# A change to a kernel

A Trainium2 kernel in raw Bass. Each change is traced through the code before it is run; then its result is given, and at the end why.

## The inputs

From the reference program:

~~~python
kernel_name = 'mk_conv_seq_d4_conv_nhwc256_r2_772e75'
~~~

The reference program's inputs, by name, type and shape:

~~~text
x: float32 [2, 32, 32, 128]
L0_conv_qkv_w: float32 [128, 384]
L0_conv_qkv_b: float32 [384]
L0_conv_rpb: float32 [8, 13, 13]
L0_conv_proj_w: float32 [128, 128]
L0_conv_proj_b: float32 [128]
L0_conv_g1_w: float32 [128, 32]
L0_conv_g1_b: float32 [32]
L0_conv_g2_w: float32 [32, 1]
L0_conv_g2_b: float32 [1]
L0_conv_ln_g: float32 [128]
L0_conv_ln_b: float32 [128]
L1_conv_kernel: float32 [3, 3, 128]
L2_conv_Wq: float32 [128, 128]
L2_conv_bq: float32 [128]
L2_conv_Wk: float32 [128, 128]
L2_conv_bk: float32 [128]
L2_conv_Wv: float32 [128, 128]
L2_conv_bv: float32 [128]
L2_conv_gamma: float32 [1]
L3_conv_afno_w1: float32 [2, 16, 8, 64]
L3_conv_afno_b1: float32 [2, 16, 64]
L3_conv_afno_w2: float32 [2, 16, 64, 8]
L3_conv_afno_b2: float32 [2, 16, 8]
L3_conv_wq: float32 [128, 128]
L3_conv_bq: float32 [128]
L3_conv_wk: float32 [128, 128]
L3_conv_bk: float32 [128]
L3_conv_wv: float32 [128, 128]
L3_conv_bv: float32 [128]
L3_conv_lnk_g: float32 [8, 16]
L3_conv_lnk_b: float32 [8, 16]
L3_conv_lnv_g: float32 [8, 16]
L3_conv_lnv_b: float32 [8, 16]
L3_conv_wo: float32 [128, 128]
L3_conv_bo: float32 [128]
L3_conv_w_up: float32 [1024, 128]
L3_conv_b_up: float32 [1024]
L3_conv_w_down: float32 [128, 1024]
L3_conv_b_down: float32 [128]
L3_conv_n1_g: float32 [128]
L3_conv_n1_b: float32 [128]
L3_conv_n2_g: float32 [128]
L3_conv_n2_b: float32 [128]
L3_conv_n3_g: float32 [128]
L3_conv_n3_b: float32 [128]
~~~

## The kernel

This version passes the check below. Parts that the changes do not touch are left out, as marked.

~~~python
from contextlib import ExitStack
import numpy as np
import concourse.bass as bass
from concourse import mybir
F32 = mybir.dt.float32
BF16 = mybir.dt.bfloat16
F32R = mybir.dt.float32r
ALU = mybir.AluOpType
ACT = mybir.ActivationFunctionType
AXIS = mybir.AxisListType
C = 128
IMG, H, W = 2, 32, 32
TOK = H * W
T = IMG * TOK
TILE = 512
NT = T // TILE
NH, HD = 8, 16
HG = 4
NG = NH // HG
NB = IMG * NG
K = 7
NCH = TOK // 128
NEG = -float(2 ** 100)
PARTS = 3 * HD
NPAIR = NH // 2
QR, QC = 8, 16
KCOLS = QC + K // 2
K0 = (0, 5, 13, 21)
KR = (11, 14, 14, 11)
BLOCKS = ((6, 5), (5, 5, 4), (5, 5, 4), (5, 6))
VROWS = (0, 6, 5, 10, 15, 13, 18, 23, 21, 26)
VFIRST = (0, 2, 5, 8)
NV = 2 * len(VROWS)
VS = HD + 1
VB = NH * VS
TABS = ((1, 5, 14), (0, 0, 11), (3, 21, 11))
NU = IMG * (H // QR) * (W // QC) * NG
NB_AF, BS, EXPF = 16, 8, 8
PE_TAPS = (1, 3, 4, 5, 7)
DVE_TAPS = (0, 2, 6, 8)
HALF = C // 2
KX = W // 2 + 1
NF = KX * IMG * H
DH_G = 16
FF = 8 * C // 128
def window(n):
    return np.clip(np.arange(n) - K // 2, 0, n - K)
def unit(u):
    w = u % 16
    if w < 8:
        return u // 16, 1 + w // 2 % 2, w // 4, w % 2
    return u // 16, (0, 3)[w // 4 - 2], w // 2 % 2, w % 2
def table_at(rb, half):
    at = 0
    for group, rows in (((1, 2), 14), ((0,), 11), ((3,), 11)):
        n = rows * KCOLS
        if rb in group:
            return at + half * NH * n, n
        at += 2 * NH * n
TABN = 2 * NH * KCOLS * (14 + 11 + 11)
def kx_order():
    return [0, W // 2] + list(range(1, W // 2))
def shape_constants():
    c = {}
    eye = np.eye(C)
    c["ident"] = eye
    c["cen"] = eye - 1.0 / C
    c["avg"] = np.full((C, C), 1.0 / C)
    den = np.zeros((C, C))
# ... lines 70 to 90 left out
    for f in range(W):
        kx = (0, W // 2)[f] if f < 2 else f // 2
        im = f >= 2 and f % 2
        ang = 2 * np.pi * kx * k / W
        f1[:, f] = n * (-np.sin(ang) if im else np.cos(ang))
# ... lines 96 to 123 left out
def place_constants():
    at, parts, n = {}, [], 0
    for name, a in shape_constants().items():
        at[name] = (n, a.shape[1])
        parts.append(a.astype(np.float32))
        n += a.shape[1]
    return at, np.ascontiguousarray(np.concatenate(parts, axis=1))
CAT, CONSTS = place_constants()
VEC = ["bq0_0", "bq0_1", "bk0_0", "bk0_1", "pb0", "lng0", "lnb0", "g1b", "g2b"] + [f"kc{i}" for i in range(9)] + \
      [f"b{a}2_{p}" for a in "qk" for p in range(2)] + ["bn2_0", "bn2_1", "ls_q", "ls_k"] + [f"lb{a}_{p}" for a in "qk" for p in range(2)] + ["bv2", "gamma", "n1g", "n1b", "n2g", "n2b", "n3g", "n3b", "bq3", "bk3", "bv3", "bo3", "bdn",
       "lvg", "lvb"] + [f"bup{i}" for i in range(FF)] + [f"ab1_{i}" for i in range(16)] + ["ab2_0", "ab2_1", "bv0"]
VAT = {n: i for i, n in enumerate(VEC)}
# ... lines 136 to 138 left out
VI = NCH * VB + HD
# ... lines 140 to 143 left out
LOOSE = ("den", "heads", "gated", "centre", "centred", "norm")
def l2_order():
    order = []
    for n in range(2 * NB):
        for r in range(16):
            order.append(("first", n, r))
            if n and r == 1:
                order.append(("max", n - 1, 0))
            if (n, r) in L2_JOBS:
# ... lines 153 to 159 left out
    for kind, i, k in order:
        loose = kind in LOOSE or (kind, i) == ("nproj", 1)
        c += kind in ("first", "max") or not (loose or k)
        p += kind in ("first", "max")
        slot.append(-1 if loose else c)
        done.append(p)
        at[kind, i, k] = len(slot) - 1
    before = []
# ... lines 168 to 174 left out
def places(ws):
    at, n = {}, 0
    for name, w in ws:
        at[name] = (n, w)
        n += w
    return at, n
def build(nc, io):
# ... lines 182 to 185 left out
    with ctx:
        start = {}
        def sb(name, shape, dt=F32):
            start[name] = (nc.sbuf_base + 31) // 32 * 32
            return ctx.enter_context(nc.sbuf_tensor(name, shape, dt))
        def rounded(name, region, column, shape):
            return nc.alloc_sbuf_tensor_at(name, shape, F32R, offset=start[region] + 4 * column)
        sems = {}
        def sem(name):
            if name not in sems:
                sems[name] = ctx.enter_context(nc.semaphore(name))
            return sems[name]
        ps = ctx.enter_context(nc.psum_tensor("ps", [128, 8, TILE], F32))
# ... lines 199 to 220 left out
        def cc(name):
            o, n = CAT[name]
            return cst[:, o:o + n]
        def vv(name, n=1):
            return vec[:, VAT[name]:VAT[name] + n]
        def ww(t, at, name):
            o, n = at[name]
            return t[:, o:o + n]
        ident, cen, avg, dens = cc("ident"), cc("cen"), cc("avg"), cc("den")
        def table(rb, half, h):
            o, n = table_at(rb, half)
            return r_tab[:, o + h * n:o + (h + 1) * n]
        qk0 = r_stk[:, 0:8192].rearrange("p (i a g n) -> p i a g n", i=IMG, a=2, g=NG)
        vreg = (r_v, r_prt)
        def value_block(img, block, head, rows):
            o = block * VB + head * VS
            return vreg[img][0:rows, o:o + 32]
        def value2(c, head):
            o = VI * (c // NCH) + VB * (c % NCH) + VS * head
            return r_v[:, o:o + 32]
        def values2(img):
            return r_v[:, VI * img:VI * img + VB * NCH].rearrange("p (c h d) -> p c h d", c=NCH, h=NH)
        def value_dims(region, first, blocks, rows):
            return region[0:rows, VB * first:VB * (first + blocks)].rearrange("p (n d) -> p n d", d=VS)[:, :, 0:HD]
        def sums_at(region, blocks):
            return region[:, 0:VB * blocks].rearrange("p (n d) -> p n d", d=VS)[:, :, HD]
        stkr = rounded("stkr", "r_stk", 0, [C, 12288])[:, :].rearrange("p (s a e n) -> p s a e n", s=3, a=2, e=2)
        stk3r = rounded("stk3r", "r_tab", 0, [C, 4096])[:, :].rearrange("p (a e n) -> p a e n", a=2, e=2)
        def stack(b):
            return stkr[:, b] if b < 3 else stk3r
# ... lines 251 to 253 left out
        NK = 14 * KCOLS
# ... lines 255 to 258 left out
        def piece(region, column):
            return region[:, column:column + TILE]
        def rec(layer, i):
            return piece(r_stk, 8192 + TILE * (i % 4) if i < 4 or layer == 3 else 4096 + TILE * (i - 4))
        def og(i):
            return oraw[:, 2 * (i // 4) + i % 2, tile(i // 2 % 2)]
# ... lines 265 to 269 left out
        def sqs(k, t):
            if k == 0:
                return piece(r_v, 1024 * t) if t < 2 else piece(r_tab, W3N + TILE * (t - 2))
            return piece(r_p, TILE * t)
        def rss(k, t):
            return sqs(0, t) if k == 0 else piece(r_p, 2048 + TILE * t)
        def t1s(k, t):
            if k == 0:
                return piece(r_v, 1024 * t + TILE) if t < 2 else piece(r_tab, W3N + TILE * t)
            return piece(r_p, 4096 + TILE * t)
        sq1, t1b = r_tab[:, W3N:W3N + 1024], r_tab[:, W3N + 1024:W3N + 2048]
        def cen_bank(k, t):
            return 4 + t
        def var_bank(k, t):
            return t
        def den_bank(layer, i):
            return 7 if layer == 3 and i < 4 else i if layer == 4 else (4, 5, 6, 7)[i - 4]
        tmp = r_prt[:, 0:2048].rearrange("p (t n) -> p t n", n=TILE)
        x3n = r_o[:, 0:2048]
# ... lines 289 to 298 left out
        FT = 384
# ... lines 300 to 316 left out
        HRING, GRING, LAG = 8, 4, 4
# ... lines 318 to 324 left out
        def tile(t):
            return slice(t * TILE, (t + 1) * TILE)
        def up_item(e):
            return e // 4, 2 * (e % 2) + e // 2 % 2
        def up_slot(t, p):
            return 4 * t + p // 2 + 2 * (p % 2)
        def up_bias(half, e):
            t, p = up_item(e)
            return vv(f"ab1_{8 * half + 4 * t + p}")
        def mm(out, lhsT, rhs, start=True, stop=True, **kw):
            return nc.tensor.matmul(out, lhsT, rhs, start=start, stop=stop, **kw)
        nblk, fa, acn = [0], [0], [0]
        for u in range(NU):
            nb = len(BLOCKS[unit(u)[1]])
            nblk.append(nblk[-1] + nb)
# ... lines 340 to 343 left out
        DEN, BC, HB, CEN, VAR = {20: 0, 22: 1, 24: 2, 26: 3}, {21: 0, 23: 1, 31: 2, 33: 3}, {25: 0, 28: 1}, {27: 0, 30: 1}, {29: 0, 32: 1}
        NB2 = 2 * NB
        order, slot, taken, at, before = l2_order()
        conv_end = len(PE_TAPS) - 1
        def l2_bank(u):
            tail = u - NCH * HG * (NB2 - 1)
            return 4 + u % 3 if tail < 0 else tail % 7
# ... lines 351 to 356 left out
            def load_table(rb, half, first, heads):
                o, n = table_at(rb, half)
                cols = slice(o + first * n, o + (first + heads) * n)
                sp.dma_start(r_tab[:, cols], io["tab"][:, cols]).then_inc(sem(f"in_tab{rb}{half}{first // HG}"), 16)
# ... lines 361 to 390 left out
        def _(pe):
            def project2(j, bank):
                pr, a = j // 2, 1 - j % 2
                o = W2A[("wq2", "wk2")[a]][0] + C * pr
                for t in range(2):
                    last = mm(ps[:, bank + t, :], w2[:, o:o + C], x2[:, tile(t)])
                last.then_inc(sem("pj2"), 1)
            def natural2(b, t, bank):
                o = W2A["wn2"][0] + C * (b % NG)
                mm(ps[:, bank + t, :], w2[:, o:o + C], x2[:, tile(2 * (b // NG) + t)]).then_inc(sem("np2"), 1)
            def values_2(img, part, bank):
                for c in range(4 * part, 4 * part + 4):
                    o = TOK * img + 128 * c
                    last = mm(ps[:, bank + c // 4, 128 * (c % 4):128 * (c % 4) + 128], x2[:, o:o + 128], ww(w2, W2A, "wv2"))
                last.then_inc(sem("v"), 1)
            def project0(img, n, bank):
                g, t, a = n // 4, n // 2 % 2, n % 2
                w = ww(w0, W0A, ("wq", "wk")[a])[:, C * g:C * (g + 1)]
                mm(ps[:, bank, :], w, xt[:, tile(2 * img + t)]).then_inc(sem("qk0"), 1)
            def values0(img, j, bank):
                if j == 0:
                    pe.wait_ge(sem("xwin"), 2 * img + 2)
                for i in range(4):
                    block_ = 4 * j + i
                    o = KCOLS * (H * (block_ // 10) + VROWS[block_ % 10])
                    last = mm(ps[0:6 * KCOLS, bank, C * i:C * (i + 1)], xwin[:, o:o + 6 * KCOLS], ww(w0, W0A, "wv"))
                last.then_inc(sem("v0"), 1)
            def denominator(layer, i):
                t, g = i // 2, i % 2
                mm(ps[:, den_bank(layer, i), :], dens, oraw[:, 2 * (t // 2) + g, tile(t % 2)]).then_inc(sem("den"), 1)
            def heads(layer, t, wa, wb):
                pe.wait_ge(sem("og"), 2 * t + 2)
                mm(ps[:, t, :], wa, og(2 * t), stop=False)
                mm(ps[:, t, :], wb, og(2 * t + 1), start=False).then_inc(sem("hb"), 1)
            def centre(k, t, src, ready):
                pe.wait_ge(sem(ready), t + 1)
                mm(ps[:, cen_bank(k, t), :], cen, src(t)).then_inc(sem("cen"), 1)
            def variance(k, t):
                pe.wait_ge(sem("sq"), NT * k + t + 1)
                mm(ps[:, var_bank(k, t), :], avg, sqs(k, t)).then_inc(sem("var"), 1)
            def norm(k, src, ready):
                for t in range(NT):
                    centre(k, t, src, ready)
                    if t:
                        variance(k, t - 1)
                variance(k, NT - 1)
# ... lines 437 to 479 left out
            def l0_job(s):
# ... lines 481 to 521 left out
                elif s in BC:
# ... lines 523 to 526 left out
                    elif t == 2:
                        pe.wait_ge(sem("cenb"), 2)
                        pe.wait_ge(sem("sq"), 2)
                    else:
                        pe.wait_ge(sem("lv"), 2)
                    mm(ps[:, 7, :], ones[32 * t:32 * t + 1, :], gz[32 * t:32 * t + 1, :]).then_inc(sem("gb"), 1)
                elif s in HB:
# ... lines 534 to 536 left out
                    if t:
                        pe.wait_ge(sem("cenb"), 1)
                    mm(ps[:, 7, :], pwg[0], og(2 * t), stop=False)
                    mm(ps[:, 7, :], pwg[1], og(2 * t + 1), start=False).then_inc(sem("hb"), 1)
                elif s in CEN:
                    t = CEN[s]
                    pe.wait_ge(sem("y0"), t + 1)
                    if t == 0:
                        pe.wait_ge(sem("lnd"), 4)
                    else:
                        pe.wait_ge(sem("lv"), 1)
                    mm(ps[:, 7, :], cen, ysum[:, t, :]).then_inc(sem("cen"), 1)
                elif s in VAR:
                    t = VAR[s]
                    pe.wait_ge(sem("sq"), t + 1)
# ... lines 552 to 571 left out
            pe.wait_ge(sem("vones"), 4)
            for s in range(1, NU + 2):
                if s <= NU:
                    l0_turn(s - 1, 0)
                    l0_turn(s - 1, 1)
                if s > 1:
                    l0_values(s - 2)
                if s <= NU and len(BLOCKS[unit(s - 1)[1]]) == 3:
                    l0_turn(s - 1, 2)
                if s + 1 < NU:
                    l0_scores(s + 1)
                l0_job(s)
            pe.wait_ge(sem("tt0"), HG * NU)
            pe.wait_ge(sem("ptA"), fa[NU])
            pe.wait_ge(sem("ptD"), NU)
            pe.wait_ge(sem("acc0"), acn[-1])
            pe.wait_ge(sem("sig"), NT)
            pe.wait_ge(sem("kd"), 9)
            def tap(t, k, bank):
                i = PE_TAPS[k]
                r0 = 16 * (t % 2) + i // 3
                return mm(ps[:, bank, :], kd[:, i, :], pad[:, t // 2, r0:r0 + 16, i % 3:i % 3 + W], start=k == 0, stop=k == conv_end)
# ... lines 594 to 623 left out
            def l2_first(n, r, bank):
                b, qh, pr, qt, kh = n // 2, n % 2, r // 8, r // 2 % 4, r % 2
                if r % 8 == 0:
                    if b:
                        pe.wait_ge(sem(f"stk2_{b}"), 24 * 16)
                    else:
                        pe.wait_ge(sem("sp2"), 2 * pr + 2)
                q0 = qh * TILE + 128 * qt
                for e in range(2):
                    rows = slice(64 * e, 64 * e + PARTS)
                    last = mm(ps[:, bank + e, :], stack(b)[rows, 0, pr, q0:q0 + 128], stack(b)[rows, 1, pr, tile(kh)])
                last.then_inc(sem("s1_2"), 1)
            def l2_turn(n, bank):
                pe.wait_ge(sem("zmax"), n + 1)
                for pr in range(2):
                    for qt in range(4):
                        o = C * (4 * pr + qt)
                        last = nc.tensor.transpose(ps[:, bank + pr, C * qt:C * (qt + 1)], zmax[:, o:o + C], ident)
                last.then_inc(sem("s1_2"), 1)
            def l2_entry(e):
                kind, i, k = order[e]
                bank = 2 * (slot[e] % 2)
                if slot[e] >= 0 and (k == 0 or kind in ("first", "max")):
                    slot_free(slot[e])
                if kind == "first":
# ... lines 649 to 666 left out
                elif kind == "centre":
                    pe.wait_ge(sem("xb"), 1)
                    pe.wait_ge(sem("y0"), 4)
                    mm(ps[:, 4 + k, :], cen, ysum[:, 2 + k, :]).then_inc(sem("cen"), 1)
                elif kind == "variance":
                    pe.wait_ge(sem("sq"), 4)
# ... lines 673 to 682 left out
            def l2_second(u):
# ... lines 684 to 687 left out
                if u == 0:
                    pe.wait_ge(sem("cenb"), 4)
                tail = u - NCH * HG * (NB2 - 1)
                if tail >= 0:
# ... lines 692 to 714 left out
            for u in range(32 * NB2):
# ... lines 716 to 718 left out
                l2_second(u)
                if u % 4 == 3 and u > 4:
                    l2_values(u // 4 - 1)
            l2_values(NB2 * NCH - 1)
# ... lines 723 to 767 left out
            def af_up(q):
                half, (o, n) = q // 3, ftiles[q % 3]
                for e in range(8):
                    cnt = 8 * q + e
                    t, p = up_item(e)
                    rows = slice(HALF * (p // 2), HALF * (p // 2) + HALF)
                    if cnt >= 6:
                        pe.wait_ge(sem("ahA" if cnt % 2 == 0 else "ahD"), (cnt - 6) // 2 + 1)
                    mm(ps[:, cnt % 6, 0:n], aw1[rows, half, t, p, :], sf[half][rows, o:o + n])\
                        .then_inc(sem("au"), 1)
            def af_down(q):
                half, (o, n) = q // 3, ftiles[q % 3]
                pe.wait_ge(sem("ahA"), 4 * (q + 1))
                pe.wait_ge(sem("ahD"), 4 * (q + 1))
                if q > 1:
                    pe.wait_ge(sem("tsh"), q - 1)
                for t in range(2):
                    for p in range(4):
                        last = mm(ps[32 * p:32 * p + 32, 6 + q % 2, 0:n], aw2[:, half, t, p, :],
                                  hid[:, q % 2, up_slot(t, p), 0:n], start=t == 0, stop=t == 1)
                last.then_inc(sem("ad"), 1)
# ... lines 789 to 829 left out
            norm(2, lambda t: x4[:, tile(t)], "x4_ready")
            pe.wait_ge(sem("lnout"), 2 * NT + NT)
            for a, name in enumerate(("wk3", "wv3")):
                mm(ps[:, 0, 128 * a:128 * a + 128], ww(r_tab, W3A, name), cc("cenhead"))
            pe.wait_ge(sem("cbs"), 2)
            mm(ps[:, 1, 0:256], ones[:, :], cbs).then_inc(sem("gw"), 1)
            for j in range(8):
                if j == 0:
                    pe.wait_ge(sem("gw_ev"), 2)
                for i in range(2):
                    tk = 2 * j + i
                    last = mm(ps[:, j, 256 * i:256 * i + 256], h5[:, 128 * tk:128 * tk + 128], cw)
                last.then_inc(sem("gk"), 1)
            pe.wait_ge(sem("kc_ones"), 1)
            pe.wait_ge(sem("kc"), 8)
            for img in range(IMG):
                for i in range(8):
                    pe.wait_ge(sem("kn"), 4 * img + i // 2 + 1)
                    tk = 8 * img + i
                    mm(ps[:, 3 * img, 0:C + 1], kc[:, tk, 1, 0:C], kc[:, tk, 0, :], start=i == 0, stop=i == 7)
                pe.wait_ge(sem("ksum"), img + 1)
                mm(ps[:, 3 * img + 2, 0:128], ones[:, :], ksum[:, img, :]).then_inc(sem("kv"), 1)
            for img in range(IMG):
                pe.wait_ge(sem("kvt"), img + 1)
                mm(ps[:, 6, 128 * img:128 * img + 128], kvt[:, img, :], ww(r_tab, W3A, "wo3")).then_inc(sem("kw"), 1)
                pe.wait_ge(sem("kw_ev"), img + 1)
                mm(ps[:, 7, 128 * img:128 * img + 128], ww(r_tab, W3A, "wq3"), kws[:, img, :])
                mm(ps[:, 7, 256 + img:257 + img], kws[:, img, :], vv("bq3")).then_inc(sem("km"), 1)
                pe.wait_ge(sem("km_ev"), 2 * img + 2)
            for t in range(NT):
                if t == 0:
                    pe.wait_ge(sem("kvt"), IMG)
                mm(ps[:, t, :], ms[:, t // 2, :], h5[:, tile(t)]).then_inc(sem("att"), 1)
            norm(3, lambda t: xt[:, tile(t)], "x6_ready")
            def three(out, w, x, start, stop):
                mm(out, w[0], x[0], start=start, stop=False)
                mm(out, w[0], x[1], start=False, stop=False)
                return mm(out, w[1], x[0], start=False, stop=stop)
            def up(cnt):
                t, m = cnt // FF, cnt % FF
                if cnt > 5:
                    pe.wait_ge(sem("gelu"), cnt - 5)
                s_ = slice(128 * m, 128 * m + 128)
                three(ps[:, cnt % 6, :], (whi[:, s_], wlo[:, s_]), (x7hi[:, tile(t)], x7lo[:, tile(t)]), True, True)\
                    .then_inc(sem("up"), 1)
            def down(cnt):
                t, m = cnt // FF, cnt % FF
                pe.wait_ge(sem("hidlo"), cnt + 1)
                if t > 1 and m == 0:
                    pe.wait_ge(sem("y_ready"), t - 1)
                s_ = slice(1024 + 128 * m, 1024 + 128 * m + 128)
                three(ps[:, 6 + t % 2, :], (whi[:, s_], wlo[:, s_]), (hidhi[:, cnt % HRING, :], hidlo[:, cnt % HRING, :]), m == 0, m == FF - 1)\
                    .then_inc(sem("down"), 1)
            pe.wait_ge(sem("wsplit"), 2)
            for cnt in range(FF * NT + LAG):
                if cnt < FF * NT:
                    if cnt % FF == 0:
                        pe.wait_ge(sem("x7lo"), cnt // FF + 1)
                    up(cnt)
                if cnt >= LAG:
                    down(cnt - LAG)
        @block.scalar
        def _(act):
            def normalise(layer, items):
                for i in range(items[0], items[-1] + 2):
                    if i <= items[-1]:
                        act.wait_ge(sem("den"), 2 * NT * (layer - 3) + i + 1)
                        nc.scalar.activation(rec(layer, i), ps[:, den_bank(layer, i), :], ACT.Ln).then_inc(sem("lnd"), 1)
                    if i > items[0]:
                        act.wait_ge(sem("lnd"), 2 * NT * (layer - 3) + i)
                        nc.scalar.activation(rec(layer, i - 1), rec(layer, i - 1), ACT.Exp, scale=-1.0).then_inc(sem("rec"), 1)
            def square(k, t):
                act.wait_ge(sem("cen"), NT * k + t + 1)
                nc.scalar.activation(sqs(k, t), ps[:, cen_bank(k, t), :], ACT.Square).then_inc(sem("sq"), 1)
            def deviation(k, t):
                act.wait_ge(sem("var"), NT * k + t + 1)
                nc.scalar.activation(rss(k, t), ps[:, var_bank(k, t), :], ACT.Ln, bias=eps).then_inc(sem("lv"), 1)
                act.wait_ge(sem("lv"), NT * k + t + 1)
                nc.scalar.activation(rss(k, t), rss(k, t), ACT.Exp, scale=-0.5).then_inc(sem("rs"), 1)
            def norm(k, tiles=range(NT)):
                for t in range(tiles[0], tiles[-1] + 2):
                    if t <= tiles[-1]:
                        square(k, t)
                    if t > tiles[0]:
                        deviation(k, t - 1)
            logexp = "natural_log_exp_and_others"
            nc.scalar.preload_act_table_set(logexp)
            act.wait_ge(sem("in_vec"), 16)
            def keys0(img, n, bank):
                g, t = n // 4, n // 2 % 2
                act.wait_ge(sem("qk0"), 8 * img + n + 1)
                nc.scalar.activation(qk0[:, img, 1, g, tile(t)], ps[:, bank, :], ACT.Identity, bias=vv(f"bk0_{g}")).then_inc(sem("kev"), 1)
            def values0(img, j, bank):
                act.wait_ge(sem("v0"), 5 * img + j + 1)
                nc.scalar.activation(value_dims(vreg[img], 4 * j, 4, 6 * KCOLS),
                                     ps[0:6 * KCOLS, bank, :].rearrange("p (n d) -> p n d", d=HD), ACT.Copy).then_inc(sem("vev0"), 1)
            def weights0(u, h):
                n = KR[unit(u)[1]] * KCOLS
                act.wait_ge(sem("tt0"), HG * u + h + 1)
                nc.scalar.activation(score[:, u % 2, h, 0:n], score[:, u % 2, h, 0:n], ACT.Exp,
                                     bias=mx[:, HG * (u % 2) + h:HG * (u % 2) + h + 1], scale=-1.0).then_inc(sem("ex0"), 1)
            def turned0(u, kb):
                n = BLOCKS[unit(u)[1]][kb] * KCOLS
                act.wait_ge(sem("tp0"), nblk[u] + kb + 1)
                if u > 1:
                    act.wait_ge(sem("pv0"), nblk[u - 1])
                nc.scalar.activation(pt[0:n, 3 * (u % 2) + kb, :], ps[0:n, 4, :], ACT.Copy).then_inc(sem("ptA"), 1)
            def take0(group):
                img, w = group // 4, group % 4
                act.wait_ge(sem("pv0"), nblk[4 * group + 4])
                out = oraw[:, 2 * img:2 * img + 2, :].rearrange("p g (r c) -> p g r c", c=W)
                if w < 2:
                    nc.scalar.activation(out[:, :, QR:3 * QR, QC * w:QC * (w + 1)],
                                         ps[:, 6, :].rearrange("p (g r c) -> p g r c", g=NG, c=QC), ACT.Copy).then_inc(sem("acc0"), 1)
                else:
                    r0 = 0 if w == 2 else 3 * QR
                    for g in range(NG):
                        nc.scalar.activation(out[:, g, r0:r0 + QR, :].rearrange("p r (f c) -> p f r c", f=2),
                                             ps[:, 6, 256 * g:256 * g + 256].rearrange("p (f r c) -> p f r c", f=2, c=QC), ACT.Copy).then_inc(sem("acc0"), 1)
            def job0(j):
                if j < 4:
                    values0(0, j + 1, 7)
                elif j == 4:
                    act.wait_ge(sem("pbe_mm"), 1)
                    nc.scalar.activation(pbe, ps[:, 7, 0:1], ACT.Identity, bias=vv("pb0")).then_inc(sem("pbe_ready"), 1)
                elif j < V1:
                    if (j - QK1) % 2:
                        keys0(1, j - QK1, 7)
                elif j < G1:
                    values0(1, j - V1, 7)
                elif j == G1:
                    act.wait_ge(sem("g1"), 1)
                    nc.scalar.activation(g1s, ps[:, 7, :], ACT.Relu, bias=vv("g1b")).then_inc(sem("g1r"), 1)
                elif j == G2:
                    act.wait_ge(sem("gz"), 1)
                    nc.scalar.activation(gz, gz, ACT.Exp, scale=-1.0).then_inc(sem("ge"), 1)
                    act.wait_ge(sem("ge"), 1)
                    nc.scalar.activation(gz, gz, ACT.Ln, bias=ones[:, 0:1]).then_inc(sem("gl"), 1)
                elif j in DEN:
                    i = DEN[j]
                    act.wait_ge(sem("den"), i + 1)
                    nc.scalar.activation(rec(3, i), ps[:, 7, :], ACT.Ln).then_inc(sem("lnd"), 1)
                    act.wait_ge(sem("lnd"), i + 1)
                    nc.scalar.activation(rec(3, i), rec(3, i), ACT.Exp, scale=-1.0).then_inc(sem("rec"), 1)
                elif j in BC:
                    t = BC[j]
                    act.wait_ge(sem("gb"), t + 1)
                    nc.scalar.activation(gate[:, t, :], ps[:, 7, :], ACT.Exp, scale=-1.0).then_inc(sem("sig"), 1)
                elif j in CEN:
                    t = CEN[j]
                    act.wait_ge(sem("cen"), t + 1)
                    nc.scalar.activation(sqs(0, t), ps[:, 7, :], ACT.Square).then_inc(sem("sq"), 1)
                elif j in VAR:
                    t = VAR[j]
                    act.wait_ge(sem("var"), t + 1)
                    nc.scalar.activation(rss(0, t), ps[:, 7, :], ACT.Ln, bias=eps).then_inc(sem("lv"), 1)
                    act.wait_ge(sem("lv"), t + 1)
                    nc.scalar.activation(rss(0, t), rss(0, t), ACT.Exp, scale=-0.5).then_inc(sem("rs"), 1)
            act.wait_ge(sem("zeros"), 2)
            keys0(0, 1, 5)
            keys0(0, 3, 7)
            weights0(0, 0)
            keys0(0, 5, 5)
            weights0(0, 1)
            weights0(0, 2)
            keys0(0, 7, 7)
            weights0(0, 3)
            values0(0, 0, 6)
            values0(0, 1, 7)
            for s in range(1, NU + 2):
                if s < NU:
                    weights0(s, 0)
                if s <= NU:
                    turned0(s - 1, 0)
                if s < NU:
                    weights0(s, 1)
                if s <= NU and len(BLOCKS[unit(s - 1)[1]]) == 3:
                    turned0(s - 1, 2)
                if s < NU:
                    weights0(s, 2)
                if s > 1:
                    job0(s - 1)
                if s < NU:
                    weights0(s, 3)
                if s % 4 == 1 and s > 4:
                    take0(s // 4 - 1)
            job0(NU + 1)
            for j in range(4):
                pr, a, bank = j // 2, 1 - j % 2, (2, 0, 4, 6)[j]
                act.wait_ge(sem("pj2"), j + 1)
                if j > 1:
                    act.wait_ge(sem("sp2"), j - 1)
                nc.scalar.activation(lw[j % 2], ps[:, bank:bank + 2, :], ACT.Identity,
                                     bias=vv(("lbq_", "lbk_")[a] + str(pr)), scale=vv(("ls_q", "ls_k")[a])).then_inc(sem("low2"), 1)
            def values2_out(img, bank):
                if img == 0:
                    act.wait_ge(sem("vsum2"), 3)
                act.wait_ge(sem("v"), 2 * img + 2)
                nc.scalar.activation(values2(img)[:, :, :, 0:HD].rearrange("p c h d -> p (c h) d"),
                                     ps[:, bank:bank + 2, :].rearrange("p b (n d) -> p (b n) d", d=HD), ACT.Copy).then_inc(sem("vev2"), 1)
            values2_out(0, 2)
            def l2_entry(e):
                kind, i, k = order[e]
                bank = 2 * (slot[e] % 2)
                if kind == "den":
                    act.wait_ge(sem("og0"), 4)
                    act.wait_ge(sem("den"), i + 1)
                    nc.scalar.activation(rec(3, i), ps[:, i, :], ACT.Ln).then_inc(sem("lnd"), 1)
                    act.wait_ge(sem("lnd"), i + 1)
                    nc.scalar.activation(rec(3, i), rec(3, i), ACT.Exp, scale=-1.0).then_inc(sem("rec"), 1)
                elif kind == "nproj" and k:
                    at_ = bank if i > 1 else 4
                    act.wait_ge(sem("np2"), 2 * i)
                    if i > 1:
                        act.wait_ge(sem("nlo"), i - 1)
                    else:
                        act.wait_ge(sem("sp2"), 4)
                    nc.scalar.activation(xb.rearrange("p (b n) -> p b n", b=2), ps[:, at_:at_ + 2, :], ACT.Identity, bias=vv(f"bn2_{i % NG}")).then_inc(sem("xb"), 1)
                elif kind == "centred":
                    act.wait_ge(sem("cenb"), 4)
                    nc.scalar.activation(sq1, t1b, ACT.Square).then_inc(sem("sq"), 2)
                elif kind == "variance" and k:
                    act.wait_ge(sem("var"), 4)
                    nc.scalar.activation(sq1.rearrange("p (b n) -> p b n", b=2), ps[:, bank:bank + 2, :], ACT.Ln, bias=eps).then_inc(sem("lv"), 2)
                    act.wait_ge(sem("lv"), 4)
                    nc.scalar.activation(sq1, sq1, ACT.Exp, scale=-0.5).then_inc(sem("rs"), 2)
                elif kind == "values" and k:
                    values2_out(1, bank)
            def take2(n):
                act.wait_ge(sem("pv2"), NCH * (n + 1))
                nc.scalar.activation(oraw[:, n // 2, tile(n % 2)], ps[:, 7, :], ACT.Copy).then_inc(sem("accev2"), 1)
            for e in range(at["max", 0, 0] + 1):
                l2_entry(e)
            for u in range(32 * NB2):
                for e in range(before[u - 1] if u else at["max", 0, 0] + 1, before[u]):
                    l2_entry(e)
                act.wait_ge(sem("s2_2"), u + 1)
                if u >= 12:
                    act.wait_ge(sem("pv2"), (u - 12) // 4 + 1)
                nc.scalar.activation(pa2[:, u % 12, :], ps[:, l2_bank(u), :], ACT.Exp).then_inc(sem("exp2"), 1)
                if u % 32 == 3 and u > 32:
                    take2(u // 32 - 1)
            take2(NB2 - 1)
            normalise(4, range(2 * NT))
            for t in range(NT):
                act.wait_ge(sem("hb"), NT + t + 1)
                nc.scalar.activation(tmp[:, t, :], ps[:, t, :], ACT.Identity, bias=gb2, scale=vv("gamma")).then_inc(sem("gx"), 1)
            norm(1)
            for t in range(NT):
                act.wait_ge(sem("fa"), t + 1)
                nc.scalar.activation(x3t[:, tile(t)], ps[:, t, :], ACT.Copy).then_inc(sem("fa_ev"), 1)
            for t in range(NT):
                act.wait_ge(sem("fc"), t + 1)
                nc.scalar.activation(zt[:, tile(t)], ps[:, t, :], ACT.Copy).then_inc(sem("fc_ev"), 1)
            def take_columns(img, half, eng_copy):
                m = 2 * img + half
                s = sf[half].rearrange("p (k i h) -> p k i h", i=IMG, h=H)
                g0 = ps[:, 4, 96 * m:96 * m + 96].rearrange("p (k h) -> p k h", h=H)
                g1 = ps[:, (5, 6, 7, 0)[m], 0:448].rearrange("p (k h) -> p k h", h=H)
                eng_copy(s[:, 0:3, img, :], g0)
                eng_copy(s[:, 3:KX, img, :], g1)
            for img in range(IMG):
                act.wait_ge(sem("fd"), 4)
                take_columns(img, 0, lambda o, i: nc.scalar.activation(o, i, ACT.Copy).then_inc(sem("fdA"), 1))
            def shrink_in(q):
                half, (o, n) = q // 3, ftiles[q % 3]
                act.wait_ge(sem("ad"), q + 1)
                if q > 1:
                    act.wait_ge(sem("yf"), q - 1)
                nc.scalar.activation(tsh[:, q % 2, 0:n], ps[:, 6 + q % 2, 0:n], ACT.Identity, bias=vv(f"ab2_{half}")).then_inc(sem("tsh"), 1)
            for q in range(6):
                half, (o, n) = q // 3, ftiles[q % 3]
                for m in range(0, 8, 2):
                    act.wait_ge(sem("au"), 8 * q + m + 1)
                    if q > 1:
                        act.wait_ge(sem("ad"), q - 1)
                    nc.scalar.activation(hid[:, q % 2, m, 0:n], ps[:, (8 * q + m) % 6, 0:n], ACT.Relu,
                                         bias=up_bias(half, m)).then_inc(sem("ahA"), 1)
                if q:
                    shrink_in(q - 1)
            shrink_in(5)
            for i in range(5):
                act.wait_ge(sem("ba"), i + 1)
                n = 256 if i == 4 else 512
                for o in range(2):
                    nc.scalar.activation(yt[:, o, 256 * i:256 * i + n // 2].rearrange("p (m c) -> p m c", c=16),
                                         ps[:, i, 0:n].rearrange("p (m o c) -> p m o c", o=2, c=16)[:, :, o, :],
                                         ACT.Copy).then_inc(sem("ba_ev"), 1)
            for t in range(NT):
                act.wait_ge(sem("bc"), t + 1)
                nc.scalar.activation(zt2[:, tile(t)], ps[:, t, :], ACT.Copy).then_inc(sem("bc_ev"), 1)
            norm(2)
            act.wait_ge(sem("gw"), 1)
            nc.scalar.activation(cw, ps[:, 0, 0:256], ACT.Copy).then_inc(sem("gw_ev"), 1)
            nc.scalar.activation(cwb, ps[:, 1, 0:256], ACT.Copy).then_inc(sem("gw_ev"), 1)
            for j in range(8):
                act.wait_ge(sem("kc"), j + 1)
                nc.scalar.activation(ksq[:, 512 * j:512 * j + 512].rearrange("p (m n) -> p m n", n=C), kcm[:, 4 * j:4 * j + 4, 0:C], ACT.Square).then_inc(sem("ksq"), 1)
            for i in range(2):
                s = slice(128 * i, 128 * i + 128)
                act.wait_ge(sem("kvar"), 4 * (i + 1))
                nc.scalar.activation(rsk[:, s], rsk[:, s], ACT.Ln, bias=eps, scale=1.0 / DH_G).then_inc(sem("klv"), 1)
                act.wait_ge(sem("klv"), i + 1)
                nc.scalar.activation(rsk[:, s], rsk[:, s], ACT.Exp, scale=-0.5).then_inc(sem("krs"), 1)
            for img in range(IMG):
                act.wait_ge(sem("kw"), img + 1)
                nc.scalar.activation(kws[:, img, :], ps[:, 6, 128 * img:128 * img + 128], ACT.Copy).then_inc(sem("kw_ev"), 1)
                act.wait_ge(sem("km"), img + 1)
                nc.scalar.activation(ms[:, img, :], ps[:, 7, 128 * img:128 * img + 128], ACT.Copy).then_inc(sem("km_ev"), 1)
                nc.scalar.activation(bvecs[:, img:img + 1], ps[:, 7, 256 + img:257 + img], ACT.Identity, bias=vv("bo3")).then_inc(sem("km_ev"), 1)
            norm(3)
            for cnt in range(FF * NT):
                act.wait_ge(sem("up"), cnt + 1)
                if cnt >= GRING:
                    act.wait_ge(sem("hidlo"), cnt - GRING + 1)
                nc.scalar.activation(hidraw[:, cnt % GRING, :], ps[:, cnt % 6, :], ACT.Gelu, bias=vv(f"bup{cnt % FF}")).then_inc(sem("gelu"), 1)
        @block.vector
        def _(dve):
            v = nc.vector
            def maxima(n):
                m = mx[:, 32 * (n % 2):32 * (n % 2) + 32]
                z, zr = (a.rearrange("p (g x) -> p g x", x=64) for a in (zmax, zmaxr[:, :]))
                dve.wait_ge(sem("p1"), taken[at["first", n, 15]])
                v.tensor_tensor(mm16[:, :], m[:, 0:16], m[:, 16:32], ALU.max).then_inc(sem("m16"), 1)
                dve.wait_ge(sem("m16"), n + 1)
                if n:
                    dve.wait_ge(sem("s1_2"), taken[at["max", n - 1, 0]])
                else:
                    dve.wait_ge(sem("zero_max"), 1)
                v.tensor_scalar(zr[:, :, PARTS], mm16[:, :], -1.0, None, ALU.mult).then_inc(sem("zhi"), 1)
                dve.wait_ge(sem("zhi"), n + 1)
                v.scalar_tensor_tensor(zr[:, :, PARTS + 1], mm16[:, :], -1.0, z[:, :, PARTS], ALU.mult, ALU.subtract).then_inc(sem("zmax"), 1)
            def l2_entry(e):
# ... lines 1163 to 1179 left out
                elif kind == "centred":
                    dve.wait_ge(sem("cen"), 4)
                    v.tensor_copy(t1b.rearrange("p (b n) -> p b n", b=2), ps[:, 4:6, :]).then_inc(sem("cenb"), 2)
                elif kind == "norm":
                    norm0b()
                elif kind == "conv" and k == 0:
                    taps(1)
                elif kind == "conv" and k == conv_end:
                    dve.wait_ge(sem("tap"), 2 * len(DVE_TAPS))
                    dve.wait_ge(sem("conv"), 4)
                    both = x2[:, TOK:T].rearrange("p (b n) -> p b n", b=2)
                    v.tensor_tensor(both, ps[:, bank:bank + 2, :], both, ALU.add).then_inc(sem("x2_ready"), 2)
            def normalised(layer, items):
                for i in items:
                    dve.wait_ge(sem("rec"), 2 * NT * (layer - 3) + i + 1)
                    v.tensor_tensor(og(i), og(i), rec(layer, i), ALU.mult)\
                        .then_inc(sem("og"), 1)
            def norm(k, g, b, out, tiles=range(NT)):
                for t in tiles:
                    dve.wait_ge(sem("rs"), NT * k + t + 1)
                    centred = t1s(k, t) if k == 0 else ps[:, cen_bank(k, t), :]
                    v.scalar_tensor_tensor(t1s(k, t), centred, vv(g), rss(k, t), ALU.mult, ALU.mult).then_inc(sem("ng"), 1)
                    dve.wait_ge(sem("ng"), NT * k + t + 1)
                    dst, src = out(t), t1s(k, t)
                    if len(dst.shape) == 3:
                        src = src.rearrange("p (r c) -> p r c", c=W)
                    v.tensor_scalar(dst, src, vv(b), None, ALU.add).then_inc(sem("lnout"), 1)
            dve.wait_ge(sem("in_vec"), 16)
            v.tensor_scalar(gb2, vv("bv2"), vv("gamma"), None, ALU.mult).then_inc(sem("gb2"), 1)
            def taps(img):
                dve.wait_ge(sem("lnout"), 2 * (img + 1))
                dst = x2[:, TOK * img:TOK * (img + 1)].rearrange("p (r c) -> p r c", c=W)
                for j, i in enumerate(DVE_TAPS):
                    src = pad[:, img, i // 3:i // 3 + H, i % 3:i % 3 + W]
                    if j == 0:
                        v.tensor_scalar(dst, src, vv(f"kc{i}"), None, ALU.mult).then_inc(sem("tap"), 1)
                    else:
                        dve.wait_ge(sem("tap"), len(DVE_TAPS) * img + j)
                        v.scalar_tensor_tensor(dst, src, vv(f"kc{i}"), dst, ALU.mult, ALU.add).then_inc(sem("tap"), 1)
            def add_taps(t):
                dve.wait_ge(sem("tap"), len(DVE_TAPS))
                dve.wait_ge(sem("conv"), t + 1)
                v.tensor_tensor(x2[:, tile(t)], ps[:, t, :], x2[:, tile(t)], ALU.add).then_inc(sem("x2_ready"), 1)
            def norm0b():
                dve.wait_ge(sem("rs"), 4)
                v.scalar_tensor_tensor(t1b, t1b, vv("lng0"), sq1, ALU.mult, ALU.mult).then_inc(sem("ng"), 2)
                dve.wait_ge(sem("ng"), 4)
                v.tensor_scalar(pad[:, 1, 1:1 + H, 1:1 + W], t1b.rearrange("p (r c) -> p r c", c=W), vv("lnb0"), None, ALU.add).then_inc(sem("lnout"), 2)
            def norm0(tiles):
                norm(0, "lng0", "lnb0", lambda t: pad[:, t // 2, 1 + 16 * (t % 2):17 + 16 * (t % 2), 1:1 + W], tiles)
            def queries0(img, n, bank):
                g, t = n // 4, n // 2 % 2
                dve.wait_ge(sem("qk0"), 8 * img + n + 1)
                out = qk0[:, img, 0, g].rearrange("p (f r c) -> p r f c", f=2, c=QC)[:, 16 * t:16 * t + 16]
                v.tensor_scalar(out, ps[:, bank, :].rearrange("p (r f c) -> p r f c", f=2, c=QC), vv(f"bq0_{g}"), float(HD) ** -0.5, ALU.add, ALU.mult).then_inc(sem("qev"), 1)
            def scores0(u, h):
                img, rb, half, g = unit(u)
                n = KR[rb] * KCOLS
                if h == 0:
                    if u == 1:
                        dve.wait_ge(sem("in_tab101"), 16)
                    elif u < 16 and u % (4 if u < 8 else 2) == 0:
                        dve.wait_ge(sem(f"in_tab{rb}{half}0"), 16)
                    if u > 1:
# ... lines 1244 to 1248 left out
            def turned0(u):
                n = BLOCKS[unit(u)[1]][1] * KCOLS
                dve.wait_ge(sem("tp0"), nblk[u] + 2)
                if u > 1:
                    dve.wait_ge(sem("pv0"), nblk[u - 1])
                v.tensor_copy(pt[0:n, 3 * (u % 2) + 1, :], ps[0:n, 5, :]).then_inc(sem("ptD"), 1)
            def gated0(t):
                dve.wait_ge(sem("hb"), t + 1)
                dve.wait_ge(sem("sig"), t + 1)
                v.scalar_tensor_tensor(x2[:, tile(t)], ps[:, 7, :], pbe, gate[:, t, :], ALU.add, ALU.mult).then_inc(sem("yg"), 1)
            def job0(j):
                if QK1 <= j < V1:
                    if (j - QK1) % 2 == 0:
                        queries0(1, j - QK1, 7)
                elif j == G2:
                    dve.wait_ge(sem("g2"), 1)
                    v.tensor_scalar(gz, ps[:, 7, :], vv("g2b"), -87.0, ALU.add, ALU.max).then_inc(sem("gz"), 1)
                elif j in HB:
                    gated0(HB[j])
                elif j in CEN:
                    t = CEN[j]
                    dve.wait_ge(sem("cen"), t + 1)
                    v.tensor_copy(t1s(0, t), ps[:, 7, :]).then_inc(sem("cenb"), 1)
            queries0(0, 0, 4)
            queries0(0, 2, 6)
# ... lines 1274 to 1278 left out
            scores0(0, 3)
            for s in range(1, NU + 2):
                if s < NU:
                    scores0(s, 0)
                    scores0(s, 1)
                if s > 1:
                    job0(s - 1)
                if s < NU:
                    scores0(s, 2)
                    scores0(s, 3)
                if s <= NU:
                    turned0(s - 1)
                if s - 2 in VAR:
# ... lines 1292 to 1324 left out
            def shrink(q):
                half, (o, n) = q // 3, ftiles[q % 3]
                dve.wait_ge(sem("tsh"), q + 1)
                v.tensor_scalar(csh[:, q % 2, 0:n], tsh[:, q % 2, 0:n], 0.01, -0.01, ALU.min, ALU.max).then_inc(sem("csh"), 1)
                dve.wait_ge(sem("csh"), q + 1)
                v.tensor_tensor(yf[half][:, o:o + n], tsh[:, q % 2, 0:n], csh[:, q % 2, 0:n], ALU.subtract).then_inc(sem("yf"), 1)
# ... lines 1331 to 1375 left out
            def step(ins):
                done[0] += 1
                ins.then_inc(sem("kvchain"), 1)
                dve.wait_ge(sem("kvchain"), done[0])
# ... lines 1380 to 1400 left out
            def finish(t):
                dve.wait_ge(sem("down"), FF * (t + 1))
                v.scalar_tensor_tensor(x2[:, tile(t)], ps[:, 6 + t % 2, :], vv("bdn"), x7[:, tile(t)], ALU.add, ALU.add)\
                    .then_inc(sem("y_ready"), 1)
            for cnt in range(FF * NT):
# ... lines 1406 to 1411 left out
                v.tensor_tensor(hidlo[:, s, :], hidraw[:, g, :], hidhi[:, s, :].bitcast(F32), ALU.subtract).then_inc(sem("hidlo"), 1)
                if cnt >= FF and cnt % FF == LAG + 1:
                    finish(cnt // FF - 1)
            finish(NT - 1)
        @block.gpsimd
        def _(pool):
# ... lines 1418 to 1420 left out
            def windows(img):
                rows = xt[:, TOK * img:TOK * (img + 1)].rearrange("p (r c) -> p r c", c=W)
                for half in range(2):
                    c0 = (W - KCOLS) * half
                    g.tensor_copy(xwin[:, H * KCOLS * half:H * KCOLS * (half + 1)].rearrange("p (r c) -> p r c", c=KCOLS),
                                  rows[:, :, c0:c0 + KCOLS]).then_inc(sem("xwin"), 1)
# ... lines 1427 to 1444 left out
            def normalised0(i):
                pool.wait_ge(sem("rec"), i + 1)
                g.tensor_tensor(og(i), og(i), rec(3, i), ALU.mult).then_inc(sem("og0"), 1)
            def residual0(t):
                pool.wait_ge(sem("yg"), t + 1)
                g.tensor_tensor(ysum[:, t, :], x2[:, tile(t)], xt[:, tile(t)], ALU.add).then_inc(sem("y0"), 1)
# ... lines 1451 to 1455 left out
            residual0(1)
            pool.wait_ge(sem("tt0"), HG * NU)
            g.memset(zmax, 0.0).then_inc(sem("zero_max"), 1)
            pool.wait_ge(sem("in_cst"), 16)
            pool.wait_ge(sem("pv0"), nblk[NU])
            pool.wait_ge(sem("lnout"), 2)
            for img in range(IMG):
# ... lines 1463 to 1465 left out
            def weighted(img):
                pool.wait_ge(sem("vev2"), img + 1)
                if img == 0:
                    pool.wait_ge(sem("vsum2"), 4)
                dims = values2(img)[:, :, :, 0:HD]
                g.tensor_tensor(dims, dims, cc("mult").unsqueeze(2).unsqueeze(3).to_broadcast([C, NCH, NH, HD]), ALU.mult).then_inc(sem("vsc"), 1)
# ... lines 1472 to 1474 left out
            def blank(b):
                for a in range(2):
                    for i, rows in enumerate((slice(32, 64), slice(96, 128))):
                        if b == 1 and a + i == 0:
                            pool.wait_ge(sem("y0"), 4)
                        elif b == 2 and a + i == 0:
                            pool.wait_ge(sem("nlo"), 1)
                        else:
                            pool.wait_ge(sem("blank"), 4 * (b - 1) + 2 * a + i)
                        g.memset(stack(b)[rows, a, :, :].bitcast(F32), float(a)).then_inc(sem("blank"), 1)
            def natural(b):
                pool.wait_ge(sem("xb"), b)
                pool.wait_ge(sem("blank"), 4 if b == 1 else 12)
                if b > 1:
                    pool.wait_ge(sem(f"stk2_{b - 1}"), 24 * 16)
                g.tensor_copy(nhi[:, :], xb).then_inc(sem("nhi"), 1)
                pool.wait_ge(sem("nhi"), b)
                g.tensor_tensor(nlo[:, :], xb, nhi[:, :].bitcast(F32), ALU.subtract).then_inc(sem("nlo"), 1)
            for kind, i, k in order:
# ... lines 1494 to 1497 left out
                elif kind == "centred":
                    natural(1)
                    blank(2)
                    blank(3)
                elif kind == "nproj" and i > 1 and k:
                    natural(i)
                elif kind == "values" and k:
                    weighted(1)
            pool.wait_ge(sem("in_w3"), 16)
# ... lines 1507 to 1534 left out
def pack(**a):
# ... lines 1536 to 1540 left out
    def column(x):
        out = np.zeros((C, 1), f)
        out[:x.size, 0] = x
        return out
    def every(x):
        return np.broadcast_to(x.reshape(1, -1), (C, x.size)).astype(f)
    def spread(w):
        out = np.zeros((w.shape[0], NG, HG, 32), f)
        out[..., 0:HD] = w.reshape(w.shape[0], NG, HG, HD)
        return out.reshape(w.shape[0], -1)
    def triple(w):
        out = np.zeros((w.shape[0], NPAIR, 2, 64), f)
        for r in range(3):
            out[..., HD * r:HD * (r + 1)] = w.reshape(w.shape[0], NPAIR, 2, HD)
        return out.reshape(w.shape[0], -1)
# ... lines 1556 to 1563 left out
    v = {"bv0": column(qkv_b[2 * C:]),
         "pb0": column(a["L0_conv_proj_b"]), "lng0": column(a["L0_conv_ln_g"]), "lnb0": column(a["L0_conv_ln_b"]),
         "g1b": column(np.tile(a["L0_conv_g1_b"], 4)), "g2b": every(a["L0_conv_g2_b"]),
# ... lines 1567 to 1574 left out
        both = triple(a[f"L2_conv_{w_}"][None])
# ... lines 1576 to 1604 left out
    E = BS * EXPF
# ... lines 1606 to 1623 left out
    def row(names):
        return np.ascontiguousarray(np.concatenate([np.asarray(w[n], f) for n, _ in names], axis=1))
# ... lines 1626 to 1629 left out
def kernel(**inputs):
    import concourse.bacc as bacc
    from concourse.bass_utils import run_bass_kernel_spmd
    arrays = pack(**{k: np.asarray(a) for k, a in inputs.items()})
    nc = bacc.Bacc("TRN2", target_bir_lowering=False, num_devices=1)
    io = {n: nc.dram_tensor(f"in_{n}", a.shape, mybir.dt.from_np(a.dtype), kind="ExternalInput").ap() for n, a in arrays.items()}
    io["out"] = nc.dram_tensor("y", (C, T), F32, kind="ExternalOutput").ap()
    build(nc, io)
    r = run_bass_kernel_spmd(nc, [{f"in_{n}": a for n, a in arrays.items()}], core_ids=[0])
    y = r.results[0]["y"]
    return np.ascontiguousarray(y.T).reshape(IMG, H, W, C)
~~~

## The check

Each version is built for the chip and then run in the instruction-level simulator with its race detector on. The run must end, and the outputs must be finite and agree with the reference within bounds. A version can fail by a data race, a semaphore race, a deadlock, NaN or inf, wrong values, a read of memory that it has not written, or a refusal by the build. The simulator fills memory that was never written with NaN and refuses most reads of bytes that still belong to an earlier tile.

## Change 1, to the kernel above

~~~diff
--- before.py
+++ after.py
@@ -999,16 +999,15 @@
             for s in range(1, NU + 2):
                 if s < NU:
                     weights0(s, 0)
+                if s > 1:
+                    job0(s - 1)
                 if s <= NU:
                     turned0(s - 1, 0)
                 if s < NU:
                     weights0(s, 1)
+                    weights0(s, 2)
                 if s <= NU and len(BLOCKS[unit(s - 1)[1]]) == 3:
                     turned0(s - 1, 2)
-                if s < NU:
-                    weights0(s, 2)
-                if s > 1:
-                    job0(s - 1)
                 if s < NU:
                     weights0(s, 3)
                 if s % 4 == 1 and s > 4:
~~~

### Trace

1. Hunk, in diff order, all in the ACT loop `for s in range(1, NU + 2)`.
 - `job0(s - 1)` moves ahead of `turned0(s - 1, 0)`. It touches PSUM bank 7, `pbe`, `g1s`, `gz`, `gate`, `rec`, `sqs`, `rss`, value and key regions, and increments sems vev0, pbe_ready, kev, g1r, ge, gl, lnd, rec, sig, sq, lv, rs.
 - `weights0(s, 2)` moves ahead of `turned0(s - 1, 2)`. It touches `score[:, s % 2, 2]`, `mx`, tt0 and ex0.
 - The old positions of both calls vanish. No instruction, shape or wait is added or lost.

2. Sizes: NU = 2·4·2·2 = 32, so s runs 1..33. The new order is w0, job, t0, w1, w2, t2, w3, take. Bodies `l0_job`, `l0_turn`, `l0_scores`, `l0_values` and `scores0` are partly left out, so their inner waits are not visible. Their call order on PE is printed: turn(s-1,0), turn(s-1,1), values(s-2), turn(s-1,2), scores(s+1), job(s).

3. Can `job0(j)`, now ahead of `turned0(j, 0)` at ACT step j+1, deadlock? It waits on the PE result of `l0_job(j)`, issued at the end of PE step j. PE step j holds turns of unit j-1, whose evacuations `turned0(j-1, ·)` sit in ACT step j, already past. The turns of unit j come in PE step j+1, after the job. `weights0(j+1, 0)`, ahead of both in either version, needs `l0_scores(j+1)`, also from PE step j. On the printed order no edge runs back to `turned0(j, ·)`.

4. First trips. At s=1 the job is skipped; w0(1), t0(0), w1(1), w2(1), t2(0) if unit 0 has three blocks. Unit 0 gives w=0, rb=1, BLOCKS (5,5,4), so there are three. At s=2, `values0(0, 2, 7)` waits v0 ≥ 3, the PE job of step 1. That job comes before any turn of unit 1, so ACT moves on.

5. Does `weights0(s, 2)` ahead of `turned0(s-1, 2)` close a loop through DVE? It waits tt0 ≥ 4s+3, from `scores0(s, 2)`. DVE reaches that after scores0(s,0), scores0(s,1) and `job0(s-1)`. The scores come from PE step s-1, and the DVE job needs `l0_job(s-1)`, likewise PE step s-1. DVE's `turned0(s-1)` follows scores0(s,3), so it is not a prerequisite. The preceding `turned0(s-2)` needs tp0 from PE step s-1. PE's `l0_turn(s-1, 2)` reuses bank 4 after ptA of `turned0(s-1, 0)`, still ahead of w2 on ACT.

6. Jobs that cross engines. G2: ACT waits gz, from DVE `job0(G2)` in DVE step G2+1, which lies behind scores0(s,0..1) only and waits g2 from PE. HB 25 and 28 wait sig 1 and 2, made by BC 21 and 23, whole steps earlier. DVE's `if s - 2 in VAR` at s=31 concerns job 29, done by ACT at step 30; what it calls is left out.

7. Last trips. CEN 30 on PE waits lv 1, from ACT `job0(29)` at step 30. That job waits var 1 from PE step 29, so it finishes before PE's step-30 job needs it. BC 31 waits cenb 2 and sq 2, from job 30 at step 31; ACT `job0(31)` is at step 32. VAR 32 waits sq 2, and 33 waits lv 2 from `job0(32)` at s=33. At s=33 there are no turns or weights, so that trip is unchanged, and `job0(NU + 1)` follows.

8. Does the earlier job write memory whose readers were ordered by the waits in `turned0` (tp0, pv0)? The job's own wait names a PE increment of step s-1, later in PE order than values(s-3), which `act.wait_ge(sem("pv0"), nblk[u - 1])` covered. The Trainium skill's TensorE page says matmuls complete in program order, so cen, var or den implies those earlier reads. `sqs(0, 0)` in `r_v` is written after cen 1 at PE step 27; image 0 values are read for u ≤ 15, by PE step 17. The tp0 wait of turned0(s-1,0) was newer, but it protects only bank 4 and `pt`.

9. Semaphore counts: ex0 keeps the head order 0,1,2,3, ptA keeps kb 0 then 2, and job increments keep j order. A waiter on any one semaphore meets the same increments. Could ex0 mislead a transpose? Unit order and values are the same, so no.

10. `take0` stays last in its step: DEN 20 reads image 0, taken at steps 5, 9, 13, 17. Bank 6 sees no new neighbour. On bank 7 the job's ACT read still follows its own PE increment.

11. Weighing: the riskiest move is the job ahead of `turned0(s - 1, 0)`, closed by the PE loop placing `l0_job(s)` at the end of step s, ahead of the next step's turns. The remaining doubt lies in the left-out waits. The forecast is a pass.

Verdict before the run: it passes the check (chance of passing: 92 in 100).

### Result

The version failed with a data race.

~~~text
PsumBankConflict: PSUM bank conflict (core 0): Activation READ(ps) and the earlier DVE READ(ps) both use PSUM bank 7, partitions 0-31, and nothing orders them: the earlier instruction is DVE instruction #267 and engine Activation is only synchronized with DVE instructions through #264.
Prior Instruction I-5744 : DVE TensorCopy wait:S[cen]>=1 out=[dt.float32@r_v_set+512:[[4096, 128], [1, 512]]] in=[dt.float32@ps_set+3584:[[4096, 128], [1, 512]]]  update:S[cenb]++1
Current Instruction I-4123 : ACT Activation wait:S[cen]>=1 out=[dt.float32@r_v_set:[[4096, 128], [1, 512]]] in=[dt.float32@ps_set+3584:[[4096, 128], [1, 512]], 0, 1, 0] func=ActivationFunctionType.Square  update:S[sq]++1
~~~

## Trying a fix

ACT's Square (`wait:S[cen]>=1`, output at `r_v_set`) reads bank 7 while nothing orders it after DVE #267, the TensorCopy of the same bank into `r_v_set+512`. ACT knows DVE only through #264. Both are `job0(27)`, t = 0, at s = 28, and both wait only for PE's `cen`. DVE runs `scores0(28, 0)`, `scores0(28, 1)`, `job0(27)`, `scores0(28, 2)`. Before the change, ACT ran `weights0(28, 2)` ahead of its job, and its tt0 >= 115 covered the copy. The moved `job0(s - 1)` follows only `weights0(s, 0)`, with tt0 >= 113. The repair must order the two reads; a wait on `cenb`, the copy's own increment, does so for CEN 27 and 30 and keeps the new order. Other printed jobs have one non-PE reader of bank 7.

~~~diff
--- before.py
+++ after.py
@@ -979,4 +979,5 @@
                     t = CEN[j]
                     act.wait_ge(sem("cen"), t + 1)
+                    act.wait_ge(sem("cenb"), t + 1)
                     nc.scalar.activation(sqs(0, t), ps[:, 7, :], ACT.Square).then_inc(sem("sq"), 1)
                 elif j in VAR:
~~~

The Square of tile t now starts after DVE increments `cenb` to t + 1, so the two bank 7 reads are ordered for both tiles. DVE's job precedes its `turned0(s - 1)` and needs nothing printed from ACT's `turned0(s - 1, 0)`, so a loop is unlikely. The next `cenb` increment comes later on DVE, so the count is sound. The remaining risk is a left-out wait in `scores0`, or another ordering that the old job position supplied. Chance of passing: 88 in 100.

The patched version passed the check.

The run confirms that waiting on `cenb` cures the conflict, with the moved calls left in place; the patched version was not run on a chip. The kept `cen` wait is now redundant, since the copy waits for the same count. That `tt0` "covered the copy" rests on left-out lines of `scores0`, so it is likely, not shown.

## Why change 1 failed

The rule is in the Trainium skill's PSUM page: a ScalarE read together with a VectorE read of one bank and quadrant raises `PSUM_COLLISION`, mostly with wrong data. A shared producer count releases both readers and orders neither behind the other. Before the change, the wait in `weights0(s, 2)` likely supplied the order, as `tt0` is raised in left-out lines. The result would be at risk on hardware too, wherever the two reads overlap in time.

The trace in hindsight. Step 10 stopped short: "On bank 7 the job's ACT read still follows its own PE increment." That is true, but it tests only the producer and leaves out the second reader of the bank, which DVE's `job0` prints under `elif j in CEN:`. The ACT branch had no wait on `cenb`; the patched version adds it.

Step 5 had the deciding fact in hand: DVE reaches `scores0(s, 2)` after `job0(s-1)`. It used that only against a deadlock, not to ask what `tt0` at 4s+3 had been ordering for the job that now runs ahead of it.

Step 8 asked which waits the job lost, but looked only at those in `turned0` and left out the one in `weights0(s, 2)`, which the job had also been moved across. Step 11 therefore weighed the job's move ahead of `turned0(s - 1, 0)` as the riskiest, while the fault came from its move ahead of `weights0(s, 2)`. The deadlock arguments of steps 3 and 5 hold.

To carry over. When a call moves ahead of another on one engine, list every wait it crosses and ask which other engine's access that wait had ordered, reads of the same PSUM bank by ScalarE and VectorE included.
